# A change to a kernel

A Trainium2 kernel in Tile for eight cores. Each change is traced through the code before it is run; then its result is given, and at the end why.

## The inputs

From the reference program:

~~~python
kernel_name = 'mk_metaformer_d1_conv_nchw256_r4_0c400a'
_drawn_inputs = setup_float32
def setup_float32(seed: int=0):
    np.random.seed(seed)
    _w = jnp.asarray
    def _rec_inputs():
        import jax
        import jax.numpy as jnp
        _gk = jax.random.key(0)
        x = -0.0003957 + 1 * jax.random.normal(jax.random.fold_in(_gk, 1), (16, 64, 56, 56), jnp.float32)
        return x
    x = _rec_inputs()
    def _L0_conv_setup():
        import jax, jax.numpy as jnp
        import numpy as np
        B, C, H, W = (16, 64, 56, 56)
        K = 7
        G = 16
        RR = 4
        CR = C // RR
        EPS = 1e-05
        key = jax.random.key(0)
        ks = jax.random.split(key, 7)
        s1 = 1.0 / np.sqrt(C)
        s2 = 1.0 / np.sqrt(CR)
        return {'x': jax.random.normal(ks[0], (B, C, H, W), jnp.float32), 'w1': jax.random.uniform(ks[1], (CR, C), jnp.float32, -s1, s1), 'b1': jax.random.uniform(ks[2], (CR,), jnp.float32, -s1, s1), 'gamma': jnp.ones((CR,), jnp.float32), 'beta': jnp.zeros((CR,), jnp.float32), 'w2': jax.random.uniform(ks[3], (K * K * G, CR), jnp.float32, -s2, s2), 'b2': jax.random.uniform(ks[4], (K * K * G,), jnp.float32, -s2, s2)}
    _L0_conv_all = _L0_conv_setup()
    _L0_conv_in = {k: v for k, v in _L0_conv_all.items() if k in ('w1', 'b1', 'gamma', 'beta', 'w2', 'b2')}
    del _L0_conv_all
    def _L0_ffn_setup():
        import jax, jax.numpy as jnp
        import numpy as np
        TOP_K = 2
        key = jax.random.key(0)
        ks = jax.random.split(key, 4)
        B, L, D, H, E = (8, 1024, 64, 256, 8)
        s = 0.02
        return {'x': jax.random.normal(ks[0], (B, L, D), jnp.float32), 'Wg': jax.random.normal(ks[1], (D, E), jnp.float32) * s, 'bg': jnp.zeros((E,), jnp.float32), 'W1': jax.random.normal(ks[2], (E, D, H), jnp.float32) * s, 'b1': jnp.zeros((E, H), jnp.float32), 'W2': jax.random.normal(ks[3], (E, H, D), jnp.float32) * s, 'b2': jnp.zeros((E, D), jnp.float32)}
    _L0_ffn_all = _L0_ffn_setup()
    _L0_ffn_in = {k: v for k, v in _L0_ffn_all.items() if k in ('Wg', 'bg', 'W1', 'b1', 'W2', 'b2')}
    del _L0_ffn_all
    return {'x': x, 'L0_conv_w1': _L0_conv_in['w1'], 'L0_conv_b1': _L0_conv_in['b1'], 'L0_conv_gamma': _L0_conv_in['gamma'], 'L0_conv_beta': _L0_conv_in['beta'], 'L0_conv_w2': _L0_conv_in['w2'], 'L0_conv_b2': _L0_conv_in['b2'], 'L0_ffn_Wg': _L0_ffn_in['Wg'], 'L0_ffn_bg': _L0_ffn_in['bg'], 'L0_ffn_W1': _L0_ffn_in['W1'], 'L0_ffn_b1': _L0_ffn_in['b1'], 'L0_ffn_W2': _L0_ffn_in['W2'], 'L0_ffn_b2': _L0_ffn_in['b2']}
def setup_float32(seed=0):
    import zlib
    import numpy as np
    out = dict(_drawn_inputs(seed))
    spreads = {'L0_conv_gamma': (1.0, 0.2),
     'L0_conv_beta': (0.0, 0.1),
     'L0_ffn_bg': (0.0, 0.496),
     'L0_ffn_b1': (0.0, 0.8),
     'L0_ffn_b2': (0.0, 0.368)}
    factors = {'L0_conv_b1': 8.0, 'L0_ffn_Wg': 2.804, 'L0_ffn_W1': 8.0, 'L0_ffn_W2': 7.475}
    for name, (base, spread) in spreads.items():
        noise = np.random.default_rng([zlib.crc32(name.encode()), seed]).standard_normal(out[name].shape)
        drawn = base * np.exp(spread * noise) if base else spread * noise
        out[name] = jnp.asarray(drawn.astype(out[name].dtype))
    for name, factor in factors.items():
        out[name] = (out[name] * factor).astype(out[name].dtype)
    return out
def setup_inputs():
    return {k: jnp.asarray(v).astype(jnp.bfloat16) for k, v in setup_float32(0).items()}
~~~

## The kernel

This version passes the check below.

~~~python
import numpy as np
import concourse.bass as bass
import concourse.tile as tile
from concourse import mybir
BF = mybir.dt.bfloat16
F32 = mybir.dt.float32
HF = mybir.dt.float16
ACT = mybir.ActivationFunctionType
ALU = mybir.AluOpType
AX = mybir.AxisListType
H = W = 56
PX = H * W
NB = 7
TS = 448
STEPS = (4, 8, 8, 8, 8, 8, 8, 4)
NS = len(STEPS)
H0 = [sum(STEPS[:s]) for s in range(NS)]
KK = 17
M7 = 7 * KK
WP = 62
ROW = WP * 128
def input_shard_spec():
    return {"x": (("core_a", "core_b", "hbm"), None, None, None)}
def _consts():
    c = np.zeros((128, 128 + 128 + 64 + 7 + 7 * 91 + 2 * M7 + 16), np.float32)
    o = 0
    blk = np.eye(64) - 1.0 / 64
    c[0:64, 0:64] = blk
    c[64:128, 64:128] = blk
    o = 128
    c[:, o : o + 128] = np.eye(128)
    o = 256
    c[0:64, o : o + 64] = np.eye(64)
    c[64:128, o : o + 64] = np.eye(64)
    o = 320
    for w in range(7):
        c[w * KK : (w + 1) * KK, o + w] = 1.0
    o = 327
    for w in range(7):
        for i in range(7):
            for j in range(7):
                c[i * 7 + j, o + w * 91 + i * 13 + w + j] = 1.0
    o = 327 + 637
    for w in range(7):
        for k in range(KK):
            c[k, o + w * KK + k] = 1.0
    o = 327 + 637 + M7
    for p in range(112):
        h2, wc = divmod(p, 56)
        c[p, o + wc % 7 * KK : o + wc % 7 * KK + KK] = 1.0
        c[p, o + M7 + h2 * 8 + wc // 7] = 1.0
    sel = np.zeros((128, M7), np.float32)
    for w in range(7):
        for v in range(7):
            for k in range(KK):
                sel[w * KK + k, v * KK + k] = 1.0 / 56.0
    return c.astype(np.float16), sel
def kernel(tc: tile.TileContext, ins: dict, outs: list) -> None:
    nc = tc.nc
    x = ins["x"]
    out = outs[0]
    groups = [list(range(8))]
    cnp, selnp = _consts()
    cdram = nc.inline_tensor(cnp, name="k_consts")
    sdram = nc.inline_tensor(selnp, name="k_sel")
    zdram = nc.inline_tensor(np.zeros(8192, np.float16), name="k_zero")
    with (
        tc.tile_pool(name="const", bufs=1) as cp,
        tc.tile_pool(name="big", bufs=1) as bp,
        tc.tile_pool(name="work", bufs=2) as wp,
        tc.tile_pool(name="psum", bufs=1, space=bass.MemoryType.PSUM) as pp,
        tc.tile_pool(name="dram", bufs=1, space=bass.MemoryType.DRAM) as dp,
    ):
        with tc.manual_schedule(engines={mybir.EngineType.PE, mybir.EngineType.Activation, mybir.EngineType.DVE, mybir.EngineType.Pool, mybir.EngineType.SP}):
            V, S, G, P = nc.vector, nc.scalar, nc.gpsimd, nc.tensor
            x_sb = bp.tile([128, PX], BF, name="x_sb")
            xf = x[:, :, :, :].rearrange("i c h w -> (i c) (h w)")
            cst = cp.tile([128, cnp.shape[1]], HF, name="cst")
            S.dma_start(out=cst[:, 0:256], in_=cdram[:, 0:256])
            n = PX // 4
            for q in range(4):
                nc.sync.dma_start(out=x_sb[:, q * n : (q + 1) * n], in_=xf[:, q * n : (q + 1) * n])
            w1t = cp.tile([16, 64], BF, name="w1t")
            S.dma_start(out=w1t[:], in_=ins["L0_conv_w1"][:, :])
            eps_ln = cp.tile([128, 1], F32, name="eps_ln")
            V.memset(eps_ln[:], 1e-6)
            eps_bn = cp.tile([128, 1], F32, name="eps_bn")
            V.memset(eps_bn[:], 1e-5)
            warm = cp.tile([128, 1], F32, name="warm")
            S.activation(warm[:], eps_bn[:], ACT.Sqrt)
            w1m = cp.tile([16, 1], F32, name="w1m")
            w1c = cp.tile([16, 128], HF, name="w1c")
            zt = cp.tile([128, 384], HF, name="zt")
            V.memset(zt[:], 0.0)
            s_w2 = cp.tile([49, 16, KK], BF, name="s_w2")
            sel_f = cp.tile([128, M7], F32, name="sel_f")
            cen = cst[:, 0:128]
            idn = cst[:, 128:256]
            ii = cst[:, 256:320]
            sel7 = cst[:, 320:327]
            selw = cst[0:112, 327 + 637 + M7 : 327 + 637 + 2 * M7]
            msk16 = cst[0:112, 327 + 637 + 2 * M7 : 327 + 637 + 2 * M7 + 16]
            mhalf = cp.tile([128, 8], F32, name="mhalf")
            G.memset(mhalf[:], -0.5)
            wgh = cp.tile([128, 16], HF, name="wgh")
            wglo = cp.tile([128, 16], HF, name="wglo")
            G.memset(wgh[:], 0.0)
            G.memset(wglo[:], 0.0)
            b2bd = cp.tile([16, 128], BF, name="b2bd")
            G.memset(b2bd[:], 0.0)
            w1s = cp.tile([128, 2048], HF, name="w1s")
            w1p = cp.tile([128, 7 * 136], HF, name="w1p")
            V.memset(w1p[:], 0.0)
            tw = cp.tile([128, 16, 128], HF, name="tw")
            V.memset(tw[:], 0.0)
            gb = cp.tile([KK, 2], BF, name="gb")
            V.memset(gb[:, 0:1], 0.0)
            V.memset(gb[:, 1:2], 1.0)
            st = cp.tile([128, 2], F32, name="st")
            V.memset(st[:], 0.0)
            tnt = [cp.tile([128, 4, 2, 64], HF, name=f"tnt{v}") for v in range(2)]
            for v in range(2):
                V.memset(tnt[v][:, :, :, 63:64], 1.0)
            V.tensor_reduce(out=w1m[:], in_=w1t[:], axis=AX.X, op=ALU.add)
            V.tensor_scalar(out=w1m[:], in0=w1m[:], scalar1=1.0 / 64, scalar2=None, op0=ALU.mult)
            V.tensor_tensor(
                out=w1c[:].rearrange("k (i c) -> k i c", i=2), in0=w1t[:].unsqueeze(1).broadcast_to([16, 2, 64]),
                in1=w1m[:].unsqueeze(2).broadcast_to([16, 2, 64]), op=ALU.subtract,
            )
            imt = [bp.tile([128, 8 * 8 * 128], HF, name=f"im{v}") for v in range(2)]
            G.dma_start(out=s_w2[:, :, 0:16], in_=ins["L0_conv_w2"][:, :].rearrange("(t g) k -> t g k", g=16))
            G.dma_start(out=s_w2[:, :, 16:17], in_=ins["L0_conv_b2"][:].rearrange("(t g k) -> t g k", g=16, k=1))
            G.dma_start(out=cst[:, 256:], in_=cdram[:, 256:])
            w1l = cp.tile([128, 2048], BF, name="w1l")
            w1r = cp.tile([128, 2048], BF, name="w1r")
            fw1 = ins["L0_ffn_W1"]
            for i in range(2):
                G.dma_start(
                    out=w1l[64 * i : 64 * i + 64, :].rearrange("c (e h) -> c e h", e=8),
                    in_=fw1[:, :, :].rearrange("e c h -> c e h"),
                )
            last = fw1[:, 63, :]
            G.dma_start(
                out=w1r[:].rearrange("c (e h) -> c e h", e=8),
                in_=bass.AP(last.tensor, last.offset, [[0, 128], [64 * 256, 8], [1, 256]]),
            )
            img_t = dp.tile([WP, WP, 128], HF, name="img_t")
            for a in (0, 59):
                G.dma_start(
                    out=img_t[a : a + 3, :, :].rearrange("w h c -> (w h c)").rearrange("(p f) -> p f", p=128),
                    in_=zt[:, 0:186],
                )
                G.dma_start(out=img_t[3:59, a : a + 3, :].rearrange("w h c -> w (h c)"), in_=zt[0:56, :])
            G.dma_start(out=gb[0:16, 0:1], in_=ins["L0_conv_gamma"][:].rearrange("(k o) -> k o", o=1))
            G.dma_start(out=gb[0:16, 1:2], in_=ins["L0_conv_beta"][:].rearrange("(k o) -> k o", o=1))
            G.dma_start(out=sel_f[:], in_=sdram[:, :])
            wgl = cp.tile([128, 2, 8], BF, name="wgl")
            wgd = cp.tile([128, 8], F32, name="wgd")
            w2s = cp.tile([128, 16, 64], BF, name="w2s")
            G.tensor_tensor(out=w1s[:], in0=w1l[:], in1=w1r[:], op=ALU.subtract)
            xnt = bp.tile([112, 28, 128], HF, name="xnt")
            ss = wp.tile([112, 56], F32, name="ssx", bufs=1)
            sd = wp.tile([112, 56], F32, name="sdx", bufs=1)
            rs = wp.tile([112, 56], F32, name="rsx", bufs=1)
            def center(b, t):
                for j in range(4):
                    q = 4 * b + j
                    P.matmul(t[:112, j * 128 : (j + 1) * 128], x_sb[:, q * 112 : (q + 1) * 112], cen, start=True, stop=True)
                return t[:112, :]
            def hpair():
                t = pp.tile([128, 2, 512], F32, name="cx", tag="h", bufs=2)
                return [t[:, 0, :], t[:, 1, :]]
            def rstd(f):
                S.activation(sd[:, f], ss[:, f], ACT.Sqrt, bias=eps_ln[:112, :], scale=1.0 / 64)
                V.reciprocal(rs[:, f], sd[:, f])
            def normalize(b, t):
                V.tensor_tensor(
                    out=xnt[:, 4 * b : 4 * b + 4, :].rearrange("p j (i c) -> p (j i) c", i=2),
                    in0=t.rearrange("p (g c) -> p g c", c=64),
                    in1=rs[:, 8 * b : 8 * b + 8].unsqueeze(2).broadcast_to([112, 8, 64]),
                    op=ALU.mult,
                )
            def put_img(b0, b1, eng=nc.sync):
                for h2 in range(2):
                    eng.dma_start(
                        out=img_t[3:59, 3 + 8 * b0 + h2 : 3 + 8 * b1 + h2 - 1 : 2, :],
                        in_=xnt[56 * h2 : 56 * h2 + 56, 4 * b0 : 4 * b1, :],
                    )
            def load_im(s, engines=(nc.sync,)):
                rb, h0 = STEPS[s], H0[s]
                im = imt[s % 2]
                for wb in range(8):
                    src = img_t[7 * wb : 7 * wb + 13, h0 : h0 + rb + 6, :]
                    engines[wb % len(engines)].dma_start(
                        out=im[0:91, wb * rb * 128 : (wb + 1) * rb * 128],
                        in_=bass.AP(src.tensor, src.offset, [[128, 7], [ROW, 13], [1, rb * 128]]),
                    )
            for b0, nb, tag in ((0, 2, "h"), (2, 2, "h"), (4, 1, "y"), (5, 1, "y"), (6, 1, "w")):
                if nb == 2:
                    t = pp.tile([128, 2, 512], F32, name="cx", tag="h", bufs=2)
                else:
                    t = pp.tile([128, 1, 512], F32, name="cx1", tag=tag, bufs=2 if tag == "y" else 1)
                for v in range(nb):
                    center(b0 + v, t[:, v, :])
                sq = wp.tile([112, 2, 512], BF, name="sq", bufs=2)
                S.activation(sq[:, 0:nb, :], t[:112, 0:nb, :], ACT.Square)
                V.tensor_reduce(
                    out=ss[:, 8 * b0 : 8 * (b0 + nb)], in_=sq[:, 0:nb, :].rearrange("p b (g c) -> p (b g) c", c=64),
                    axis=AX.X, op=ALU.add,
                )
                if b0 == 0:
                    psw = pp.tile([128, 512], F32, name="psw", tag="m", bufs=1)
                    P.matmul(psw[:, 0:16], w1c[:], idn[0:16, 0:16], start=True, stop=True)
                    V.tensor_copy(
                        w1p[:].rearrange("p (w f) -> p w f", f=136)[:, :, 0:16],
                        psw[:, 0:16].unsqueeze(1).broadcast_to([128, 7, 16]),
                    )
                if b0 == 2:
                    rstd(slice(0, 16))
                    c2 = hpair()
                    t0 = center(0, c2[0])
                    t1 = center(1, c2[1])
                    normalize(0, t0)
                    put_img(0, 1)
            normalize(1, t1)
            put_img(1, 2)
            rstd(slice(16, 56))
            raw = [pp.tile([128, 512], F32, name=f"raw{i}", tag="y", bufs=2) for i in range(2)]
            for w in range(7):
                for i in range(2):
                    P.matmul(
                        raw[i][:M7, 0:TS], w1p[64 * i : 64 * i + 64, w * M7 : (w + 1) * M7],
                        x_sb[64 * i : 64 * i + 64, w : w + 447 * 7 + 1 : 7], start=w == 0, stop=w == 6,
                    )
            load_im(0)
            rexp, rrep, rr, rawsb = [], [], [], []
            for i in range(2):
                a = wp.tile([112, 28, 16], HF, name="rexp")
                V.tensor_tensor(
                    out=a[:], in0=rs[:, i:56:2].unsqueeze(2).broadcast_to([112, 28, 16]),
                    in1=msk16.unsqueeze(1).broadcast_to([112, 28, 16]), op=ALU.mult,
                )
                rexp.append(a)
            for i in range(2):
                a = cp.tile([128, TS], F32, name=f"rawsb{i}")
                S.copy(a[:M7, :], raw[i][:M7, 0:TS])
                rawsb.append(a)
                t = pp.tile([128, 512], F32, name="rrep", tag=("w", "m")[i], bufs=1)
                P.matmul(t[:M7, 0:TS], selw, rexp[i][:].rearrange("p q f -> p (q f)"), start=True, stop=True)
                rrep.append(t)
            for w in range(7):
                ps = pp.tile([128, 512], F32, name="ps_tw", tag="y", bufs=2)
                P.matmul(
                    ps[:91, 0 : 16 * KK], cst[0:49, 327 + w * 91 : 327 + (w + 1) * 91],
                    s_w2[:].rearrange("t g k -> t (g k)"), start=True, stop=True,
                )
                S.copy(tw[0:91, :, w * KK : (w + 1) * KK], ps[:91, 0 : 16 * KK].rearrange("p (g k) -> p g k", g=16))
            bns = cp.tile([128, 2, 6], F32, name="bns")
            for i in range(2):
                V.tensor_tensor(out=rawsb[i][:M7, :], in0=rawsb[i][:M7, :], in1=rrep[i][:M7, 0:TS], op=ALU.mult)
                V.bn_stats(bns[:M7, i, :], rawsb[i][:M7, :])
            mv = cp.tile([128, 2], F32, name="mv")
            V.bn_aggr(mv[:M7, :], bns[:M7, :, :])
            V.tensor_copy(st[:M7, 0:1], mv[:M7, 0:1])
            V.scalar_tensor_tensor(
                out=st[:M7, 1:2], in0=mv[:M7, 0:1], scalar=mv[:M7, 0:1], in1=mv[:M7, 1:2], op0=ALU.mult, op1=ALU.add
            )
            stall = cp.tile([128, 8, 2], F32, name="stall")
            with tc.collective(replica_groups=groups, shared_outs=[stall[:]], sems=1) as cc:
                (recv,) = cc.sems
                inc = cc.remote_dma_broadcast_einops(stall[:], st[:], remote_sem=recv, repeat="R p f -> S p R f")
                cc.wait_inc(recv, inc, acquire=[stall[:]])
            psg = pp.tile([128, 512], F32, name="ps_gb", tag="y", bufs=2)
            P.matmul(psg[:M7, 0:2], cst[0:KK, 327 + 637 : 327 + 637 + M7], gb[:], start=True, stop=True)
            gbr = cp.tile([128, 2], F32, name="gbr")
            V.tensor_copy(gbr[:M7, :], psg[:M7, 0:2])
            load_im(1, (nc.gpsimd, nc.sync))
            c2 = hpair()
            for b in (2, 3):
                normalize(b, center(b, c2[b % 2]))
            wg = ins["L0_ffn_Wg"]
            for i in range(2):
                G.dma_start(out=wgl[64 * i : 64 * i + 64, 0, :], in_=wg[:, :])
            wgrow = wg[63, :]
            G.dma_start(out=wgl[:, 1, :], in_=bass.AP(wgrow.tensor, wgrow.offset, [[0, 128], [1, 8]]))
            for i in range(2):
                G.dma_start(
                    out=w1s[64 * i + 63 : 64 * i + 64, :],
                    in_=ins["L0_ffn_b1"][:, :].rearrange("(o e) h -> o (e h)", o=1),
                )
            for i in range(2):
                G.dma_start(out=b2bd[8 * i : 8 * i + 8, 64 * i : 64 * i + 64], in_=ins["L0_ffn_b2"][:, :])
            for v in range(2):
                z = zdram[0:1]
                G.dma_start(out=imt[v][91:128, :], in_=bass.AP(z.tensor, z.offset, [[0, 37], [1, 8192]]))
            G.dma_start(out=w2s[:], in_=ins["L0_ffn_W2"][:, :, :].rearrange("e (a p) c -> p (e a) c", a=2))
            G.tensor_tensor(out=wgd[:], in0=wgl[:, 0, :], in1=wgl[:, 1, :], op=ALU.subtract)
            for i in range(2):
                p = slice(64 * i, 64 * i + 64)
                f = slice(8 * i, 8 * i + 8)
                G.tensor_copy(wgh[p, f], wgd[p, :])
                G.tensor_tensor(out=wglo[p, f], in0=wgd[p, :], in1=wgh[p, f], op=ALU.subtract)
            for i in range(2):
                G.dma_start(
                    out=wgh[64 * i + 63 : 64 * i + 64, 8 * i : 8 * i + 8],
                    in_=ins["L0_ffn_bg"][:].rearrange("(o e) -> o e", o=1),
                )
            psn = pp.tile([128, 512], F32, name="ps_st", tag="m", bufs=1)
            P.matmul(psn[:M7, 0:16], sel_f[:M7, :], stall[:M7].rearrange("p r f -> p (r f)"), start=True, stop=True)
            bnp = cp.tile([128, 8], F32, name="bnp")
            nv, sdb, rsd, sca, nms, shf = (bnp[:M7, j : j + 1] for j in range(6))
            tot = bnp[:M7, 6:8]
            V.tensor_reduce(out=tot, in_=psn[:M7, 0:16].rearrange("p (r f) -> p f r", f=2), axis=AX.X, op=ALU.add)
            V.scalar_tensor_tensor(out=nv, in0=tot[:, 0:1], scalar=tot[:, 0:1], in1=tot[:, 1:2], op0=ALU.mult, op1=ALU.subtract)
            V.tensor_scalar(out=nv, in0=nv, scalar1=0.0, scalar2=None, op0=ALU.min)
            S.activation(sdb, nv, ACT.Sqrt, bias=eps_bn[:M7, :], scale=-1.0)
            c2 = hpair()
            normalize(4, center(4, c2[0]))
            put_img(2, 5, S)
            V.reciprocal(rsd, sdb)
            V.tensor_tensor(out=sca, in0=gbr[:M7, 0:1], in1=rsd, op=ALU.mult)
            V.tensor_tensor(out=nms, in0=tot[:, 0:1], in1=sca, op=ALU.mult)
            V.tensor_tensor(out=shf, in0=gbr[:M7, 1:2], in1=nms, op=ALU.subtract)
            r_sb = bp.tile([128, 2, TS], F32, name="r_sb")
            for s0 in (0, 1, NS - 1):
                rb = STEPS[s0]
                n = NS - 2 if s0 == 1 else 1
                for i in range(2):
                    f = slice(8 * H0[s0], 8 * (H0[s0] + n * rb))
                    S.activation(
                        r_sb[:M7, i, f].rearrange("p (s w h) -> p s w h", w=8, h=rb),
                        rawsb[i][:M7, f].rearrange("p (s h w) -> p s w h", w=8, h=rb),
                        ACT.Relu, bias=shf, scale=sca,
                    )
            normalize(5, center(5, c2[1]))
            normalize(6, center(6, hpair()[0]))
            put_img(5, 7)
            S.activation(warm[:], eps_bn[:], ACT.Gelu)
            prods, x2s, tns, wts, wbcs, gtss, hss = {}, {}, {}, {}, {}, {}, {}
            def conv(s, j):
                rb = STEPS[s]
                if j == 0:
                    prods[s] = wp.tile([M7, 64, 128], HF, name="prod", bufs=2)
                nc_ = 64 // rb
                i, cb = divmod(j, rb)
                imv = imt[s % 2][:, 0 : 8 * rb * 128].rearrange("p (a c) -> p a c", c=128)
                rv = r_sb[:M7, i, 8 * H0[s] : 8 * (H0[s] + rb)]
                if s < 2:
                    if j % 2 == 1:
                        return
                    y = pp.tile([128, 2, 512], F32, name="yy", tag="h", bufs=2)
                    nb, kr = 2, 91
                else:
                    y = pp.tile([128, 1, 512], F32, name="y", tag="y", bufs=2)
                    nb, kr = 1, 128
                for v in range(nb):
                    yv = y[:, v, :].rearrange("p (a c) -> p a c", c=nc_)
                    for gi in range(nc_ // 4):
                        c0 = nc_ * (cb + v) + 4 * gi
                        P.matmul(
                            yv[:, :, 4 * gi : 4 * gi + 4], tw[0:kr, c0 // 4, :],
                            imv[0:kr, :, 64 * i + c0 : 64 * i + c0 + 4],
                            start=True, stop=True,
                        )
                c0 = 64 * i + nc_ * cb
                ov = prods[s][:, 0 : 8 * rb, c0 : c0 + nb * nc_].rearrange("p a (v c) -> p v a c", v=nb)
                in0 = y[:M7, :, :].rearrange("p v (a c) -> p v a c", c=nc_)
                in1 = rv.unsqueeze(1).unsqueeze(3).broadcast_to([M7, nb, 8 * rb, nc_])
                if (s, j) in ((1, 4), (1, 10)):
                    yt = wp.tile([M7, 2, 512], HF, name="yt", bufs=1)
                    S.copy(yt[:], y[:M7, :, :])
                    in0 = yt[:].rearrange("p v (a c) -> p v a c", c=nc_)
                    G.tensor_tensor(out=ov, in0=in0, in1=in1, op=ALU.mult)
                else:
                    V.tensor_tensor(out=ov, in0=in0, in1=in1, op=ALU.mult)
            chunks = {8: (0, 128, 256, 320), 4: (0, 96)}
            ln = {}
            def combine(s, part):
                rb = STEPS[s]
                if part == 0:
                    ln["px2"] = pp.tile([128, 512], F32, name="px2", tag="m", bufs=1)
                    P.matmul(ln["px2"][:, 0 : W * rb], idn, x_sb[:, W * H0[s] : W * (H0[s] + rb)], start=True, stop=False)
                px2 = ln["px2"]
                for wb in range(4 * part, 4 * part + 4):
                    for h in range(rb):
                        P.matmul(
                            px2[:, h * W + wb * 7 : h * W + wb * 7 + 7], prods[s][:, wb * rb + h, :], sel7[:M7, :],
                            start=False, stop=wb == 7 and h == rb - 1,
                        )
            def evac(on_dve, out, in_):
                if on_dve:
                    V.tensor_copy(out, in_)
                else:
                    S.copy(out, in_)
            def x2_copy(s):
                n = W * STEPS[s]
                x2s[s] = wp.tile([128, TS], HF, name="x2", bufs=4)
                evac(s == NS - 1, x2s[s][:, 0:n], ln["px2"][:, 0:n])
            def ln_center(s):
                pc = ln["pc"] = pp.tile([128, 512], F32, name="pc", tag="m", bufs=1)
                for j, o in enumerate(chunks[STEPS[s]]):
                    P.matmul(pc[:, j * 128 : (j + 1) * 128], x2s[s][:, o : o + 128], cen, start=True, stop=True)
            def ln_square(s):
                sq = ln["sq"] = wp.tile([128, 512], F32, name="sq2", bufs=1)
                n = 64 * STEPS[s]
                S.activation(sq[:, 0:n], ln["pc"][:, 0:n], ACT.Square)
            def ln_stats(s):
                ss = wp.tile([128, 8], F32, name="ss")
                n = STEPS[s]
                V.tensor_reduce(
                    out=ss[:, 0:n], in_=ln["sq"][:, 0 : 64 * n].rearrange("p (g c) -> p g c", c=64), axis=AX.X, op=ALU.add
                )
                ve = wp.tile([128, 8], F32, name="ve")
                V.tensor_scalar(out=ve[:, 0:n], in0=ss[:, 0:n], scalar1=1.0 / 64, scalar2=1e-5, op0=ALU.mult, op1=ALU.add)
                ln["rs"] = wp.tile([128, 8], F32, name="rs")
                G.tensor_tensor(out=ln["rs"][:, 0:n], in0=ve[:, 0:n], in1=mhalf[:, 0:n], op=ALU.pow)
            def ln_apply(s):
                tt = tnt[s % 2]
                n = STEPS[s]
                V.tensor_tensor(
                    out=tt[:].rearrange("p j i c -> p (j i) c")[:, 0:n, 0:63],
                    in0=ln["pc"][:].rearrange("p (g c) -> p g c", c=64)[:, 0:n, 0:63],
                    in1=ln["rs"][:, 0:n].unsqueeze(2).broadcast_to([128, n, 63]),
                    op=ALU.mult,
                )
            def ln_back(s):
                tt = tnt[s % 2]
                ptn = ln["ptn"] = pp.tile([128, 512], F32, name="ptn", tag="m", bufs=1)
                for j, o in enumerate(chunks[STEPS[s]]):
                    P.matmul(
                        ptn[:, o : o + 128], tt[:, j, :, :].rearrange("p i c -> p (i c)"), idn,
                        start=True, stop=True,
                    )
            def tn_copy(s):
                tns[s] = wp.tile([128, TS], HF, name="tn", bufs=2)
                n = W * STEPS[s]
                evac(s == NS - 1, tns[s][:, 0:n], ln["ptn"][:, 0:n])
            def gates_mm(s):
                pg = ln["pg"] = pp.tile([128, 512], F32, name="pg", tag="w", bufs=1)
                for j, o in enumerate(chunks[STEPS[s]]):
                    for v, wt in enumerate((wgh, wglo)):
                        P.matmul(
                            pg[:, j * 16 : (j + 1) * 16], tns[s][:, o : o + 128], wt[:],
                            start=v == 0, stop=v == 1,
                        )
            def gtile(s, name, dt=F32, e=8):
                return wp.tile([128, 8, e], dt, name=name)[:, 0 : STEPS[s], :]
            def gates_k(s):
                n = STEPS[s]
                g = ln["g"] = gtile(s, "g")
                V.tensor_copy(g, ln["pg"][:, 0 : 8 * n].rearrange("p (g e) -> p g e", e=8))
            def gates_a(s):
                n = STEPS[s]
                g = ln["g"]
                m1 = ln["m1"] = gtile(s, "m1", e=1)
                V.tensor_reduce(out=m1.rearrange("p g o -> p (g o)"), in_=g, axis=AX.X, op=ALU.max)
                msk = ln["msk"] = gtile(s, "msk")
                V.tensor_tensor(out=msk, in0=g, in1=m1.broadcast_to([128, n, 8]), op=ALU.is_equal)
            def gates_b(s):
                n = STEPS[s]
                g = ln["g"]
                g2 = gtile(s, "g2")
                V.scalar_tensor_tensor(out=g2, in0=ln["msk"], scalar=-1e30, in1=g, op0=ALU.mult, op1=ALU.add)
                m2 = ln["m2"] = gtile(s, "m2", e=1)
                V.tensor_reduce(out=m2.rearrange("p g o -> p (g o)"), in_=g2, axis=AX.X, op=ALU.max)
                sl = ln["sl"] = gtile(s, "sl")
                V.tensor_tensor(out=sl, in0=g, in1=m2.broadcast_to([128, n, 8]), op=ALU.is_ge)
                dm = ln["dm"] = gtile(s, "dm", e=1)
                G.tensor_tensor(out=dm, in0=ln["m1"], in1=m2, op=ALU.subtract)
            def gates_c(s):
                n = STEPS[s]
                th = gtile(s, "th", e=1)
                S.activation(th, ln["dm"], ACT.Tanh, scale=0.5)
                lo = gtile(s, "lo", e=1)
                G.tensor_scalar(out=lo, in0=th, scalar1=-0.5, scalar2=0.5, op0=ALU.mult, op1=ALU.add)
                msk, sl = ln["msk"], ln["sl"]
                G.tensor_tensor(out=msk, in0=msk, in1=th.broadcast_to([128, n, 8]), op=ALU.mult)
                G.tensor_tensor(out=sl, in0=sl, in1=lo.broadcast_to([128, n, 8]), op=ALU.mult)
                wd = ln["wd"] = gtile(s, "wd", HF)
                G.tensor_tensor(out=wd, in0=sl, in1=msk, op=ALU.add)
            def gates_t(s):
                pw = ln["pw"] = pp.tile([128, 512], F32, name="pw", tag="w" if s == NS - 1 else "y", bufs=1 if s == NS - 1 else 2)
                for j, o in enumerate(chunks[STEPS[s]]):
                    P.matmul(
                        pw[:16, o : o + 128], ln["wd"][:, 2 * j : 2 * j + 2, :].rearrange("p i e -> p (i e)"),
                        idn, start=True, stop=True,
                    )
            def gates_w(s):
                n = W * STEPS[s]
                wt = wts[s] = wp.tile([16, TS], HF, name="wt", bufs=4)
                evac(s >= NS - 2, wt[:, 0:n], ln["pw"][:16, 0:n])
                wdr = dp.tile([16, n], HF, name=f"wdr{s}")
                nc.sync.dma_start(out=wdr[:], in_=wt[:, 0:n])
                wbc = wbcs[s] = wp.tile([128, 4, 2, TS], HF, name="wbc", bufs=2)
                for i in range(2):
                    for par in range(2):
                        base = wdr[8 * i + par : 8 * i + par + 7, :]
                        nc.sync.dma_start(
                            out=wbc[64 * par : 64 * par + 64, :, i, 0:n],
                            in_=bass.AP(base.tensor, base.offset, [[0, 64], [2 * n, 4], [1, n]]),
                        )
            def up_mm(s, j):
                n = W * STEPS[s]
                m = TS // n
                ph = pp.tile([128, 2, 512], F32, name="ph", tag="h", bufs=2)
                for u in range(m):
                    c0 = (j * m + u) * 128
                    for i in range(2):
                        P.matmul(
                            ph[:, i, u * n : u * n + n], w1s[64 * i : 64 * i + 64, c0 : c0 + 128],
                            tns[s][64 * i : 64 * i + 64, 0:n], start=True, stop=True,
                        )
                hss[s, j] = ph
            def gelu(s, j):
                n = W * STEPS[s]
                m = TS // n
                hh = wp.tile([128, 2, TS], HF, name="hh", bufs=15)
                S.activation(hh[:], hss[s, j][:, :, 0:TS], ACT.Gelu)
                for u in range(m):
                    hss[s, j * m + u, "h"] = hh[:, :, u * n : u * n + n]
            def down(s, p, i):
                n = W * STEPS[s]
                if i == 0:
                    gtss[s, p] = wp.tile([128, 2, TS], HF, name="gt", bufs=6)
                elif n < TS:
                    return
                py = pp.tile([128, 512], F32, name="py", tag="y", bufs=2) if s >= NS - 3 else pp.tile([128, 512], F32, name="py", tag="w", bufs=1)
                ims_ = (i,) if n == TS else (0, 1)
                for v, im in enumerate(ims_):
                    for ch in range(2):
                        for par in range(2):
                            P.matmul(
                                py[64 * par : 64 * par + 64, v * n : v * n + n], w2s[:, (2 * p + par) * 2 + ch, :],
                                hss[s, 4 * p + 2 * par + ch, "h"][:, im, :], start=ch == 0, stop=ch == 1,
                            )
                V.tensor_tensor(
                    out=gtss[s, p][:, ims_[0] : ims_[-1] + 1, 0:n],
                    in0=py[:, 0:TS].rearrange("p (v n) -> p v n", n=n),
                    in1=wbcs[s][:, p, ims_[0] : ims_[-1] + 1, 0:n], op=ALU.mult,
                )
            def pair_sum(s, q):
                n = W * STEPS[s]
                a, b = gtss[s, 2 * q], gtss[s, 2 * q + 1]
                G.tensor_tensor(out=b[:, :, 0:n], in0=a[:, :, 0:n], in1=b[:, :, 0:n], op=ALU.add)
            evs = {}
            def acc(s):
                n = W * STEPS[s]
                pa = ln["pa"] = pp.tile([128, 512], F32, name="pa", tag="m", bufs=1)
                P.matmul(pa[:, 0:n], idn, x2s[s][:, 0:n], start=True, stop=False)
                P.matmul(pa[:, 0:n], b2bd[:], wts[s][:, 0:n], start=False, stop=False)
                for p in (1, 3) if s < NS - 2 else range(4):
                    for i in range(2):
                        P.matmul(pa[64 * i : 64 * i + 64, 0:n], ii, gtss[s, p][:, i, 0:n], start=False, stop=p == 3)
            def emit(s):
                n = W * STEPS[s]
                ot = wp.tile([128, TS], BF, name="ot", bufs=2)[:, 0:n]
                evac(s >= NS - 3, ot, ln["pa"][:, 0:n])
                if s < NS - 2:
                    evt = wp.tile([128, 8 * TS], BF, name="ev", bufs=2)[:, 0 : 8 * n]
                else:
                    o = (s - NS + 2) * 8 * TS
                    evt = imt[0][:, o : o + 8 * n].bitcast(BF)
                ev = evs[s] = evt.rearrange("p (r f) -> p r f", f=n)
                with tc.collective(replica_groups=groups, shared_outs=[ev], sems=1) as cc:
                    (recv,) = cc.sems
                    inc = cc.remote_dma_broadcast_einops(ev, ot, remote_sem=recv, repeat="R p f -> S p R f")
                    cc.wait_inc(recv, inc, acquire=[ev])
            def store(s):
                nc.sync.dma_start(
                    out=out[:, :, H0[s] : H0[s] + STEPS[s], :].rearrange("(r i) c h w -> (i c) r (h w)", i=2), in_=evs[s]
                )
            ev_at = {}
            def at(g, ph, fn, *args):
                ev_at.setdefault((g, ph), []).append((fn, args))
            C, F, E = [], [], []
            g = 0
            for s in range(NS):
                C.append(g)
                g += STEPS[s]
                E.append(g)
            lnorm = dict(comb=((0, "b"), (1, "b")), x2=(1, "z"), cen=(2, "b"), sq=(2, "z"), st=(2, "z"), ap=(4, "z"), bk=(5, "y"), tn=(6, "m"), gm=(7, "b"), gk=(7, "e"), ga=(7, "e"), gb=(7, "z"), gc=(8, "m"), gt=(9, "b2"), gw=(9, "z"))
            lfast = dict(comb=((0, "z"), (0, "z")), x2=(0, "z"), cen=(1, "b"), sq=(1, "m"), st=(1, "z"), ap=(2, "z"), bk=(4, "b"), tn=(4, "m"), gm=(5, "b"), gk=(5, "e"), ga=(5, "z"), gb=(5, "z"), gc=(6, "m"), gt=(7, "b"), gw=(7, "e"))
            lsix = dict(lnorm, gt=(9, "a"), gw=(9, "e"))
            chain = dict(x2=x2_copy, cen=ln_center, sq=ln_square, st=ln_stats, ap=ln_apply, bk=ln_back, tn=tn_copy, gm=gates_mm, gk=gates_k, ga=gates_a, gb=gates_b, gc=gates_c, gt=gates_t, gw=gates_w)
            units = {}
            for s in range(NS):
                t, e = (lfast, E[s] + 3) if s == NS - 1 else (lsix if s == NS - 2 else lnorm, E[s])
                for part in range(2):
                    o, ph = t["comb"][part]
                    at(e + o, ph, combine, s, part)
                for k, fn in chain.items():
                    at(e + t[k][0], t[k][1], fn, s)
                f = E[s] + 8 if s < NS - 1 else E[s - 1] + 16
                F.append(f)
                nu = 2 * STEPS[s]
                per = 1 if s == 0 else 2
                for u in range(nu):
                    units.setdefault(f + u // per, []).append((s, u))
                for d in range(8):
                    if s < NS - 2:
                        gd = f + 5 + d
                    elif s == NS - 2:
                        gd = f + 5 + d // 2
                    else:
                        gd = f + 1 + d // 2
                    at(gd, "c", down, s, d // 2, d % 2)
                if s < NS - 2:
                    at(f + 9, "z", pair_sum, s, 0)
                    at(f + 13, "z", pair_sum, s, 1)
                ga = f + 15 if s < NS - 2 else f + 9 if s == NS - 2 else f + 5
                at(ga, "c", acc, s)
                at(ga, "z" if s < NS - 2 else "c", emit, s)
                at(ga + (8 if s == NS - 4 else 5), "s", store, s)
                for j in range(nu):
                    at(C[s] + j // 2, "k", conv, s, j)
                if s >= 2:
                    at(C[s - 1], "s", load_im, s)
            end = max(g for g, _ in ev_at)
            for g in range(end + 1):
                def run(ph):
                    for fn, args in ev_at.get((g, ph), ()):
                        fn(*args)
                for ph in ("a", "d", "k", "b", "b2", "e", "c", "s"):
                    run(ph)
                us = units.get(g, [])
                for n, u in enumerate(us):
                    if n == 1:
                        run("m")
                    gelu(*u)
                if len(us) < 2:
                    run("m")
                for u in units.get(g + 1, []):
                    up_mm(*u)
                run("y")
                run("z")
~~~

## The check

Each version is built for the chip and then run in the instruction-level simulator with its race detector on. The run must end, and the outputs must be finite and agree with the reference within bounds. A version can fail by a data race, a semaphore race, a deadlock, NaN or inf, wrong values, a read of memory that it has not written, or a refusal by the build. The simulator fills memory that was never written with NaN and refuses most reads of bytes that still belong to an earlier tile. Tile gives a tile its slot at its first write; tiles of one tag take their slots in the order in which the code first writes them, while other ready work may be reordered; a deadlock over slots is found when the kernel is built.

## Change 1, to the kernel above

~~~diff
--- before.py
+++ after.py
@@ -543,18 +543,21 @@
                 a, b = gtss[s, 2 * q], gtss[s, 2 * q + 1]
                 G.tensor_tensor(out=b[:, :, 0:n], in0=a[:, :, 0:n], in1=b[:, :, 0:n], op=ALU.add)
             evs = {}
-            def acc(s):
-                n = W * STEPS[s]
-                pa = ln["pa"] = pp.tile([128, 512], F32, name="pa", tag="m", bufs=1)
-                P.matmul(pa[:, 0:n], idn, x2s[s][:, 0:n], start=True, stop=False)
-                P.matmul(pa[:, 0:n], b2bd[:], wts[s][:, 0:n], start=False, stop=False)
-                for p in (1, 3) if s < NS - 2 else range(4):
+            def acc(s, first, ps):
+                n = W * STEPS[s]
+                if first:
+                    tag = "w" if s in (NS - 4, NS - 1) else "m"
+                    pa = ln["pa", s] = pp.tile([128, 512], F32, name="pa", tag=tag, bufs=1)
+                    P.matmul(pa[:, 0:n], idn, x2s[s][:, 0:n], start=True, stop=False)
+                    P.matmul(pa[:, 0:n], b2bd[:], wts[s][:, 0:n], start=False, stop=False)
+                pa = ln["pa", s]
+                for p in ps:
                     for i in range(2):
                         P.matmul(pa[64 * i : 64 * i + 64, 0:n], ii, gtss[s, p][:, i, 0:n], start=False, stop=p == 3)
             def emit(s):
                 n = W * STEPS[s]
                 ot = wp.tile([128, TS], BF, name="ot", bufs=2)[:, 0:n]
-                evac(s >= NS - 3, ot, ln["pa"][:, 0:n])
+                evac(s >= NS - 3, ot, ln["pa", s][:, 0:n])
                 if s < NS - 2:
                     evt = wp.tile([128, 8 * TS], BF, name="ev", bufs=2)[:, 0 : 8 * n]
                 else:
@@ -584,7 +587,7 @@
             chain = dict(x2=x2_copy, cen=ln_center, sq=ln_square, st=ln_stats, ap=ln_apply, bk=ln_back, tn=tn_copy, gm=gates_mm, gk=gates_k, ga=gates_a, gb=gates_b, gc=gates_c, gt=gates_t, gw=gates_w)
             units = {}
             for s in range(NS):
-                t, e = (lfast, E[s] + 3) if s == NS - 1 else (lsix if s == NS - 2 else lnorm, E[s])
+                t, e = (lfast, E[s] + 2) if s == NS - 1 else (lsix if s == NS - 2 else lnorm, E[s])
                 for part in range(2):
                     o, ph = t["comb"][part]
                     at(e + o, ph, combine, s, part)
@@ -597,20 +600,38 @@
                 for u in range(nu):
                     units.setdefault(f + u // per, []).append((s, u))
                 for d in range(8):
-                    if s < NS - 2:
+                    if s < NS - 3:
                         gd = f + 5 + d
+                    elif s == NS - 3:
+                        gd = f + (5, 5, 6, 6, 7, 8, 9, 9)[d]
                     elif s == NS - 2:
                         gd = f + 5 + d // 2
                     else:
                         gd = f + 1 + d // 2
                     at(gd, "c", down, s, d // 2, d % 2)
                 if s < NS - 2:
-                    at(f + 9, "z", pair_sum, s, 0)
-                    at(f + 13, "z", pair_sum, s, 1)
-                ga = f + 15 if s < NS - 2 else f + 9 if s == NS - 2 else f + 5
-                at(ga, "c", acc, s)
-                at(ga, "z" if s < NS - 2 else "c", emit, s)
-                at(ga + (8 if s == NS - 4 else 5), "s", store, s)
+                    at(f + (9 if s < NS - 3 else 6), "z", pair_sum, s, 0)
+                    at(f + (13 if s < NS - 3 else 9), "z", pair_sum, s, 1)
+                if s < NS - 3:
+                    ga = f + 15
+                    at(ga, "y" if s == NS - 4 else "c", acc, s, True, (1, 3))
+                    at(ga, "z", emit, s)
+                    at(ga + 5, "s", store, s)
+                elif s == NS - 3:
+                    at(f + 11, "y", acc, s, True, (1, 3))
+                    at(f + 11, "z", emit, s)
+                    at(f + 18, "s", store, s)
+                elif s == NS - 2:
+                    at(f + 8, "c", acc, s, True, (0, 1))
+                    at(f + 9, "c", acc, s, False, (2, 3))
+                    at(f + 9, "c", emit, s)
+                    at(f + 14, "s", store, s)
+                else:
+                    at(f + 2, "y", acc, s, True, (0,))
+                    at(f + 3, "y", acc, s, False, (1,))
+                    at(f + 5, "c", acc, s, False, (2, 3))
+                    at(f + 5, "c", emit, s)
+                    at(f + 10, "s", store, s)
                 for j in range(nu):
                     at(C[s] + j // 2, "k", conv, s, j)
                 if s >= 2:
~~~

### Trace

1. The diff, hunk by hunk.
- `acc` gains `first` and `ps`. `pa` is stored under `ln["pa", s]`; its tag is "w" for s = 4 and 7, else "m".
- `emit` reads `ln["pa", s]`.
- Step 7's chain base goes from `E[s] + 3` to `E[s] + 2`.
- Step 5's `down` times become `f + (5,5,6,6,7,8,9,9)` and its `pair_sum` times f+6 and f+9. The `acc`, `emit` and `store` times of steps 4 to 7 are rewritten. Steps 0 to 3 keep theirs, since `ga + 8` applied only to step 4.

2. Timetable. STEPS gives C = 0,4,12,20,28,36,44,52 and E = 4,12,20,28,36,44,52,56. F = 12,20,28,36,44,52,60, and for s = 7, `E[6] + 16` = 68. The order inside one g is a,d,k,b,b2,e,c,s, first gelu, m, second gelu, `up_mm` for g+1, y, z. Calls in one cell run in insertion order, smaller s first.

3. Step 7's chain, e = 58: combine and x2 58z, cen 59b, sq 59m, st 59z, ap 60z, bk 62b, tn 62m, gm 63b, gk 63e, ga and gb 63z, gc 64m, gt 65b, gw 65e. Is the product complete by 58z? `conv(7, j)` runs at 52 + j//2, so 52 to 55, and `prods[7]` is full. x2 follows both combines in cell 58z.

4. Tag m, one slot. Does any tile get its first write while the previous one still has a later reader in the code? Sequence: pa(3) 51c, emitted 51z; px2(6) 52b to 53z; pc(6) 54b to 56z; ptn(6) 57y, read by `tn_copy` 58m; px2(7) 58z, read 58z; pc(7) 59b, read 59m and 60z; ptn(7) 62b, read 62m; pa(5) 63y, emitted 63z; pa(6) 68c, emitted 69c. Every reader precedes the next writer. The base moved to 58 fits because 58z follows 58m.

5. Tag w, one slot. Users late on: py for s < 5, pg, pw(7), and now pa(4) and pa(7). `down(4, ...)` ends at 56c. pg(6) is written 59b and read by `gates_k` 59e. pa(4) starts 59y and is read 59z. pg(7) 63b, read 63e. pw(7) 65b, read 65e. pa(7) starts 70y and is emitted 73c. Nothing takes w between 70y and 73c, as py(7) uses tag y because 7 >= NS-3. No slot cycle.

6. Split accumulation. Can something clear bits between the two parts? `first` issues the `start=True` matmul over 128 partitions and n columns, so every quadrant written later is covered. The Trainium skill's PSUM page says that a `first_mm` matmul clears bits over its own bank and quadrants. pa(6) holds bank m from 68c to 69c and pa(7) bank w from 70y to 73c, and no other tile occupies those banks then. Later parts all use `start=False`. p = 0,1 then 2,3 for step 6, and 0, then 1, then 2,3 for step 7: each p once, and `stop=p == 3` falls in the final part.

7. Are the `gt` tiles written before `acc` reads them?
- Step 4: downs 49 to 56, pair sums 53z and 57z, acc 59y.
- Step 5: p0 57, p1 58, p2 59 and 60, p3 61. Pair sum 0 at 58z follows p0 and p1; pair sum 1 at 61z follows 61c. acc(1,3) at 63y is later than both.
- Step 6: downs 65,66,67,68 in c. `acc(6, True, (0, 1))` at 68c needs only 65 and 66; the second part at 69c needs 67 and 68.
- Step 7: with n = 224, `down` with i = 1 returns and i = 0 fills both images; 69,70,71,72. acc reads p0 at 70y, p1 at 71y, p2 and p3 at 73c. All written.

8. Do the earlier downs of step 5 have their `hh`? Units 2k and 2k+1 get their gelu at 52 + k. p0 needs units 0-3 (52, 53), read 57; p1 needs 4-7 (54, 55), read 58; p2 8-11 (56, 57), read 59; p3 12-15 (58, 59), read 61. `wbc(5)` is issued at 53z. hh has 15 slots; step 6's unit u comes after the release of step 5's unit u+1, which is now released sooner.

9. `gt`, six slots. Numbering 4p0 as 0: 5p3 (7, at 61c) comes after 4p1 is freed, by acc 59y. 6p1 (9, 66c) comes after 4p3 is freed, 59y. 6p3 (11, 68c) comes after 5p1 is freed, acc 63y. 7p1 (13, 70c) follows 5p3, 63y. 7p2 and 7p3 (71c, 72c) follow 6p0 and 6p1, freed by acc(6) at 68c. Each release comes earlier in the code.

10. Tag y, two slots, around 61: py 59c, py 60c, pw(6) 61a, py 61c twice. pw(6) takes the slot of 59c's py, already multiplied. The first py of 61c follows 60c's, and the second follows pw(6), evacuated by `gates_w` at 61e. That closes.

11. Other rotating tiles. tns(7) at 62m takes tns(5)'s slot, whose last `up_mm` was emitted at g = 58. wbc(7) at 65e takes wbc(5)'s, last read 61c. x2(7) at 58z takes x2(3)'s, last read 51c. wt(7) at 65e takes wt(3)'s, also 51c.

12. The `ln` names shared by steps 6 and 7: could the earlier chain overwrite one in use? Step 6 runs st 54z, ap 56z, gk and ga 59e, gb 59z, gc 60m, gt 61a, gw 61e. Step 7 rebinds rs at 59z, pg at 63b, g at 63e, msk at 63z, wd at 64m, pw at 65b. All are later. `ln["pa", s]` is written by the `first` call before each `emit`, and no reader of plain `ln["pa"]` remains.

13. Collectives. emit order is 4 at 59z, 5 at 63z, 6 at 69c, 7 at 73c: the same order on each core. `ev` has two slots: ev(4) follows ev(2), stored at 48; ev(5) follows ev(3), stored at 56. Could a blocked queue close a ring? `store(4)` at 64s now sits on SP ahead of `gates_w(7)` at 65e, but for its data it waits only on broadcast 4, whose inputs end at 59z on every core. Pool's pow at 59z and dm at 63z follow emits 4 and 5 in the code; those broadcasts need PE work of 59y and 63y, which waits on nothing later. How the collective's handshake is placed on queues is not printed, but its call is unchanged. ev(6) and ev(7) lie in `imt[0]`, whose last conv reads are at 51; columns 0-3583 and 3584-5375 of 8192 are disjoint.

14. PE against ACT at 59: `up_mm` for 60 precedes acc(4), and needs from ACT only the gelus of 59 and earlier work, all of which precede emit(4)'s copy on ACT. No ring.

15. Forecast. No fault was found. The riskiest new access is pa(4) in bank w at 59y, one interval shared with pg(6); `gates_k` at 59e reads pg(6) first, and `emit` at 59z drains pa(4) before pg(7) at 63b. The version is expected to pass.

Verdict before the run: it passes the check (chance of passing: 92 in 100).

### Result

The version passed the check.

## Why change 1 passed

A near version deadlocked:

~~~text
concourse.bass_interp.DeadlockException: Deadlock detected!
Tile pa_2626 (needed by I-2627, InstMatmult from kernel.py::551) is waiting for a slot of tag 'm' of pool 'psum' (bufs=1); all of that tag's slots are held by pc_2617.
If the tiles on a line above must be live at the same time, raise bufs= for their tag or give some of them another tag.
Core 0, ins I-2628, InstMatmult from kernel.py::552 deadlocked waiting for instruction I-2627, InstMatmult from kernel.py::551 to start in instruction I-2628
Core 0, ins I-2629, InstMatmult from kernel.py::556 deadlocked waiting for instruction I-2628, InstMatmult from kernel.py::552 to start in instruction I-2629
[cut]
~~~

From that version to this one:

~~~diff
--- before.py
+++ after.py
@@ -547,5 +547,5 @@
                 n = W * STEPS[s]
                 if first:
-                    tag = "w" if s == NS - 1 else "m"
+                    tag = "w" if s in (NS - 4, NS - 1) else "m"
                     pa = ln["pa", s] = pp.tile([128, 512], F32, name="pa", tag=tag, bufs=1)
                     P.matmul(pa[:, 0:n], idn, x2s[s][:, 0:n], start=True, stop=False)
@@ -615,5 +615,5 @@
                 if s < NS - 3:
                     ga = f + 15
-                    at(ga, "c", acc, s, True, (1, 3))
+                    at(ga, "y" if s == NS - 4 else "c", acc, s, True, (1, 3))
                     at(ga, "z", emit, s)
                     at(ga + 5, "s", store, s)
~~~

The tightest place is where step 7's earlier chain meets step 4's late accumulation. `pc` of step 7 is first written at g = 59, phase b, in the single slot of tag m, and `ln_apply` reads it last at g = 60, phase z.

The near version put step 4's `pa` in the same tag at g = 59, phase c. Its message names the two tiles, though not the interval: `pa_2626` waits for tag 'm', held by `pc_2617`, and the next matmul I-2628 waits behind I-2627. The release did not come. In the code's order the `down` matmuls of g = 59 follow `pa` on TensorE, VectorE's multiply needs their `py`, and the `ln_apply` that frees `pc` follows that multiply. The printed part of the message does not show this ring.

Two lines differ in the passing version, and the first removes the fault. `tag = "w" if s in (NS - 4, NS - 1) else "m"` moves step 4's `pa` to w, where `gates_k` reads `pg` of step 6 at 59e. `at(ga, "y" if s == NS - 4 else "c", ...)` issues `pa` later in the same interval; phase c already comes after phase e, so `pa` follows that read either way, and the printed code shows no need of this line. `emit` drains `pa` at 59z, before `pg` of step 7 at 63b. No run shows either line alone. The deciding rule, from the message and the check's text: a one-slot tag admits the next tile only after the previous one is released.

The trace in hindsight. The forecast was right. Steps 4 and 5 decided it: step 4 gave the interval of step 7's `pc` in tag m, 59b to 60z, and step 5 counted tag w free from 59e to 63b. Recounted: the timetable, the six `gt` slots, the fifteen `hh` slots, the y-tag order and the 5376 columns used in `imt[0]`. 

Step 13 rested partly on the collective's handshake, which is not printed. The pass settles that doubt for the simulator on this schedule only; it says nothing about the chip.

To carry over. When a chain in a hand-ordered schedule is moved earlier, list every tile of each one-slot PSUM tag in emission order, and check that the last reader of each is issued before the next tile's first write and does not depend on work queued behind that write.
